# GraphSAGE and message-passing layers over a graph with edge attributes

A Trainium2 kernel in Tile, and a series of changes to it. Each change is traced through the code, then its result is given.

The fast path finds where each slot of edges begins with `near_samples`, `gather_behind` and `first_edges`, fetches the edges by indirect DMA, and turns them into one-hot operands on VectorE. TensorE multiplies these into PSUM `pair` tiles, ScalarE writes the counts into adjacency tiles of tag `a`, and the tiles are stored in `adj8[j]`. Node features in `res` are split into three BF16 terms in `parts`, and `aggregate` multiplies adjacency blocks with them for the SAGE layers and the three message layers. Small PSUM results go through `psm`, which has one slot each for the tags `tr` and `lin`, while `spare` and `room` lend bytes of `parts[1]` and `ext` to the build phase. Tracked accesses to each tile give the semaphores, and `pin` marks the instructions whose place in the order matters.

## The inputs

The reference program's inputs, by name, type and shape:

~~~text
x: float32 [6250, 64]
src: int32 [200000]
dst: int32 [200000]
edge_attr_16: float32 [200000, 16]
L0_gnn_W_l1: float32 [128, 64]
L0_gnn_b_l1: float32 [128]
L0_gnn_W_r1: float32 [128, 64]
L0_gnn_W_l2: float32 [64, 128]
L0_gnn_b_l2: float32 [64]
L0_gnn_W_r2: float32 [64, 128]
L1_gnn_W0: float32 [64, 144]
L1_gnn_b0: float32 [64]
L1_gnn_W1: float32 [64, 144]
L1_gnn_b1: float32 [64]
L1_gnn_W2: float32 [64, 144]
L1_gnn_b2: float32 [64]
L1_gnn_g0: float32 [64]
L1_gnn_be0: float32 [64]
L1_gnn_g1: float32 [64]
L1_gnn_be1: float32 [64]
~~~

## The kernel

This version passes the check below. Parts that the changes do not touch are left out, as marked.

~~~python
import math
from contextlib import ExitStack
import numpy as np
import concourse.bass as bass
import concourse.tile as tile
from concourse import mybir
from concourse.masks import make_identity
from concourse._compat import with_exitstack
F32 = mybir.dt.float32
F16 = mybir.dt.float16
BF16 = mybir.dt.bfloat16
F8 = mybir.dt.float8e3
I32 = mybir.dt.int32
AF = mybir.ActivationFunctionType
ALU = mybir.AluOpType
AX = mybir.AxisListType
PSUM = bass.MemoryType.PSUM
DRAM = bass.MemoryType.DRAM
P = 128
TW = 512
SHIFT = 9
LATER = float(TW)
EPS = 1e-5
NGRP = 7
@with_exitstack
def general_path(ctx: ExitStack, tc: tile.TileContext, x, src, dst, ea, W_l1, b_l1, W_r1, W_l2, b_l2, W_r2,
               W0, b0, W1, b1, W2, b2, g0, be0, g1, be1, out):
    nc = tc.nc
    N, D = x.shape
    E, EC = ea.shape
    H1 = W_l1.shape[0]
    NB = -(-N // P)
    NPAD = NB * P
    NT = -(-N // TW)
    LASTB = N - (NB - 1) * P
    EXT = EC + 1
    NCH = E // P
    TAIL = E - NCH * P
    GC = 22
    NG = NCH // GC
    assert NG * GC == NCH and GC % 2 == 0 and 0 < TAIL <= P and NB % NGRP == 0
    SPARE = NT * NPAD * TW
    NEL = SPARE + 2 * P
    def tw(j):
        return min(TW, NPAD - j * TW)
    dram = ctx.enter_context(tc.tile_pool(name="dram", bufs=1, space=DRAM))
    adj = dram.tile([NEL, 1], F32, name="adj")
    adj_v = adj[0:SPARE, :].rearrange("(j i p w) o -> j p i (w o)", j=NT, p=P, w=TW)
    const = ctx.enter_context(tc.tile_pool(name="const", bufs=1))
    ident = const.tile([P, P], F32, name="ident")
    make_identity(nc, ident)
    x1 = const.tile([P, NB, D], F32, name="x1")
    cnt = const.tile([D, NPAD], F32, name="cnt")
    eas = const.tile([P, NB, EXT], F32, name="eas")
    eps_t = const.tile([P, 1], F32, name="eps_t")
    nc.vector.memset(eps_t, EPS)
    one_row = const.tile([1, P], F32, name="one_row")
    nc.vector.memset(one_row, 1.0)
    wl1T = const.tile([D, H1], F32, name="wl1T")
    wr1T = const.tile([D, H1], F32, name="wr1T")
    wl2T = const.tile([H1, D], F32, name="wl2T")
    wr2T = const.tile([H1, D], F32, name="wr2T")
    bl1 = const.tile([H1, 1], F32, name="bl1")
    bl2 = const.tile([1, D], F32, name="bl2")
# ... lines 65 to 67 left out
    with tc.tile_pool(name="wload", bufs=2) as wp, tc.tile_pool(name="wps", bufs=2, space=PSUM) as wps:
        def transposed(to, of):
            p = wps.tile([P, P], F32, name="wtr")
            k, m = of.shape
            nc.tensor.transpose(p[:m, :k], of, ident[:k, :k])
            nc.vector.tensor_copy(to, p[:m, :k])
        for to, w in ((wl1T, W_l1), (wr1T, W_r1), (wl2T, W_l2), (wr2T, W_r2)):
            t = wp.tile(list(w.shape), F32, name=f"w_{w.shape[0]}")
            nc.scalar.dma_start(t, w)
            transposed(to, t)
        for n, (w, b) in enumerate(((W0, b0), (W1, b1), (W2, b2))):
            t = wp.tile([D, 2 * D + EXT], F32, name="w_cat")
            nc.scalar.dma_start(t[:, : 2 * D + EC], w)
            nc.scalar.dma_start(t[:, 2 * D + EC :], b.rearrange("(p o) -> p o", o=1))
            catT.append(const.tile([2 * D, D], F32, name=f"catT{n}"))
            srcT.append(const.tile([D, D], F32, name=f"srcT{n}"))
            extT.append(const.tile([EXT, D], F32, name=f"extT{n}"))
# ... lines 85 to 87 left out
        for n, (g, be) in enumerate(((g0, be0), (g1, be1))):
            gam.append(const.tile([D, 1], F32, name=f"gam{n}"))
            bet.append(const.tile([D, 1], F32, name=f"bet{n}"))
            nc.scalar.dma_start(gam[n], g.rearrange("(p o) -> p o", o=1))
            nc.scalar.dma_start(bet[n], be.rearrange("(p o) -> p o", o=1))
    with tc.tile_pool(name="edge", bufs=1) as ep, tc.tile_pool(name="ework", bufs=3) as ew, \
            tc.tile_pool(name="eps1", bufs=1, space=PSUM) as ps1, \
            tc.tile_pool(name="eps2", bufs=3, space=PSUM) as ps2:
        NC1 = NCH + 1
        ids = {}
        with tc.tile_pool(name="prep", bufs=1) as pp:
            ints = {}
            for nm, a in (("dst", dst), ("src", src)):
                t = pp.tile([P, NC1], I32, name=nm + "_i")
# ... lines 102 to 105 left out
                ids[nm] = ep.tile([P, NC1], F32, name=nm + "_f")
                nc.vector.tensor_copy(ids[nm], t)
            for nm, v, op in (("lo", P - 1, ALU.bitwise_and), ("hi", 7, ALU.logical_shift_right)):
                t = pp.tile([P, NC1], I32, name="part", bufs=2)
                nc.vector.tensor_single_scalar(t, ints["dst"], v, op)
                ids[nm] = ep.tile([P, NC1], F32, name=nm + "_f")
                nc.vector.tensor_copy(ids[nm], t)
            where = ep.tile([P, NC1], I32, name="where")
            t = pp.tile([P, NC1], I32, name="part", bufs=2)
            row = pp.tile([P, NC1], F32, name="row")
# ... lines 116 to 120 left out
            t = pp.tile([P, NC1], I32, name="part", bufs=2)
            nc.vector.tensor_single_scalar(t, ints["dst"], TW - 1, ALU.bitwise_and)
            nc.vector.tensor_tensor(where, where, t, ALU.bitwise_or)
        ZW = NPAD
        with tc.tile_pool(name="zero", bufs=1) as zp:
            zero = zp.tile([P, ZW], F32, name="zero")
# ... lines 127 to 139 left out
        spare = ep.tile([P, GC], I32, name="spare")
        nc.gpsimd.iota(spare, pattern=[[0, GC // 2], [P, 2]], base=SPARE, channel_multiplier=1)
        order = ep.tile([P, 2, 2 * P], F32, name="order")
# ... lines 143 to 146 left out
        iota_lo = ep.tile([P, P], F32, name="iota_lo")
        nc.gpsimd.iota(iota_lo, pattern=[[1, P]], base=0, channel_multiplier=0,
                       allow_small_or_imprecise_dtypes=True)
        iota_hi = ps1.tile([P, 64], F32, name="iota_hi")
        nc.vector.tensor_copy(iota_hi, iota_lo[:, :64])
        sums = ps1.tile([P, 2, 512], F32, name="sums")
        HA = (NB + 1) // 2
# ... lines 154 to 156 left out
        def attributes(attr, c, n):
            lo = ew.tile([P, P], F32, name="lo")
            nc.vector.tensor_scalar(lo[:n], iota_lo[:n], ids["lo"][:n, c : c + 1], None, ALU.is_equal)
            rhs = ew.tile([P, NB, EXT], F32, name="rhs")
# ... lines 161 to 169 left out
        def equal_edges(acc, col, c, k, n):
            rows = ps2.tile([P, 2, 2, P], F32, name="rows")
# ... lines 172 to 176 left out
            for i in range(k):
                eq = ew.tile([P, 2 * P], F32, name="eq")
                eq2 = ew.tile([P, 2 * P], F32, name="eq2")
# ... lines 180 to 185 left out
        def scatter(acc, c0, m, n):
            first = ew.tile([P, GC], I32, name="first")
            nc.vector.tensor_single_scalar(first[:n, :m], acc[:n, :m], LATER, ALU.is_lt)
            idx = ew.tile([P, GC], I32, name="idx")
            nc.vector.tensor_copy(idx[:n, :m], spare[:n, :m])
            nc.vector.copy_predicated(idx[:n, :m], first[:n, :m], where[:n, c0 : c0 + m])
            for i in range(m):
# ... lines 193 to 199 left out
                for other in pairs[-2] if len(pairs) > 1 else ():
                    tc.add_manual_dep(st.ins, other.ins.name, after, reason="the same elements of A")
                pairs[-1].append(st)
        for g in range(NG):
            c0 = g * GC
            attr = ew.tile([P, GC, EC], F32, name="attr")
            nc.sync.dma_start(attr, ea_main[:, c0 : c0 + GC, :])
            acc = ew.tile([P, GC], F32, name="acc")
# ... lines 208 to 212 left out
        attr = ew.tile([P, GC, EC], F32, name="attr")
        nc.sync.dma_start(attr[:TAIL, 0, :], ea[NCH * P :, :])
        acc = ew.tile([P, GC], F32, name="acc")
# ... lines 216 to 221 left out
    ap_ = ctx.enter_context(tc.tile_pool(name="adjt", bufs=3))
    work = ctx.enter_context(tc.tile_pool(name="work", bufs=2))
    psa = ctx.enter_context(tc.tile_pool(name="psa", bufs=2, space=PSUM))
    psm = ctx.enter_context(tc.tile_pool(name="psm", bufs=3, space=PSUM))
    def aggregate(nodes, j):
        w = tw(j)
        m = nodes.shape[2]
        agg = psa.tile([P, TW], F32, name="agg")
        for g in range(NB // NGRP):
            a = ap_.tile([P, NGRP, TW], F32, name="a")
            eng = nc.sync if g % 2 == 0 else nc.scalar
            eng.dma_start(a[:, :, :w], adj_v[j, :, g * NGRP : (g + 1) * NGRP, :w])
            for i in range(NGRP):
                b = g * NGRP + i
                nc.tensor.matmul(agg[:m, :w], nodes[:, b, :], a[:, i, :w], start=(b == 0), stop=(b == NB - 1))
        return agg
    def layer_norm(y, v, nb):
        s = work.tile([P, 4], F32, name="ln_s")
        q = work.tile([P, 4], F32, name="ln_q")
        sq = work.tile([P, 4, D], F32, name="ln_sq")
        nc.vector.tensor_reduce(s[:, :nb], v, AX.X, ALU.add)
        nc.vector.tensor_single_scalar(s[:, :nb], s[:, :nb], 1.0 / D, ALU.mult)
        nc.vector.tensor_sub(v, v, s[:, :nb].unsqueeze(2).to_broadcast([P, nb, D]))
        nc.scalar.activation(sq[:, :nb, :], v, AF.Square)
        nc.vector.tensor_reduce(q[:, :nb], sq[:, :nb, :], AX.X, ALU.add)
        nc.scalar.activation(q[:, :nb], q[:, :nb], AF.Sqrt, bias=eps_t, scale=1.0 / D)
        nc.vector.reciprocal(q[:, :nb], q[:, :nb])
        nc.vector.tensor_mul(y, v, q[:, :nb].unsqueeze(2).to_broadcast([P, nb, D]))
    def to_features(to, nodes, b0, nb):
        f = nodes.shape[2]
        t = psm.tile([P, 4, P], F32, name="tr")
        for i in range(nb):
            nc.tensor.transpose(t[:f, i, :], nodes[:, b0 + i, :], ident)
        nc.scalar.copy(to[:, b0 * P : (b0 + nb) * P], t[:f, :nb, :].rearrange("f i p -> f (i p)"))
    with tc.tile_pool(name="sage", bufs=1) as sp:
        xc = sp.tile([P, NB, 2 * D], F32, name="xc")
        xT = sp.tile([D, NPAD], F32, name="xT")
        h1T = sp.tile([H1, NPAD], F32, name="h1T")
        z = sp.tile([P, NB, D], F32, name="z")
# ... lines 261 to 266 left out
        def mean(agg, j):
            w = tw(j)
            inv = work.tile([D, TW], F32, name="inv")
            nc.vector.tensor_single_scalar(inv[:, :w], cnt[:, j * TW : j * TW + w], 1.0, ALU.max)
            nc.vector.reciprocal(inv[:, :w], inv[:, :w])
            m = work.tile([D, TW], F32, name="mean")
            nc.vector.tensor_mul(m[:, :w], agg[:D, :w], inv[:, :w])
            return m
        for j in range(NT):
# ... lines 276 to 280 left out
            ph = psm.tile([P, TW], F32, name="lin")
# ... lines 282 to 284 left out
            pz = psm.tile([P, 4, P], F32, name="tr")
# ... lines 286 to 288 left out
        for j in range(NT):
# ... lines 290 to 293 left out
            po = psm.tile([P, 4, P], F32, name="tr")
# ... lines 295 to 298 left out
            v = work.tile([P, 4, D], F32, name="v")
            nc.vector.tensor_add(v[:, :nb, :], po[:, :nb, :D], xc[:, bs : bs + nb, :D])
            layer_norm(x1[:, bs : bs + nb, :], v[:, :nb, :], nb)
    with tc.tile_pool(name="mp", bufs=1) as mp:
        hT = mp.tile([D, NPAD], F32, name="hT")
        rT = mp.tile([D, NPAD], F32, name="rT")
        ext = mp.tile([EXT, NPAD], F32, name="ext")
        h = mp.tile([P, NB, D], F32, name="h")
# ... lines 307 to 310 left out
        for n in range(3):
            if n < 2:
                stats = work.tile([D, NT, nc.vector.BN_STATS_DIM], F32, name="stats")
            for j in range(NT):
# ... lines 315 to 317 left out
                both = work.tile([2 * D, TW], F32, name="both")
                nc.vector.scalar_tensor_tensor(both[:D, :w], cnt[:, s], 1.0, hT[:, s], ALU.add, ALU.mult)
                nc.scalar.copy(both[D:, :w], agg[:D, :w])
                pm = psm.tile([P, TW], F32, name="lin")
# ... lines 322 to 329 left out
                t = psm.tile([P, 4, P], F32, name="tr")
                for i in range(nb):
                    nc.tensor.transpose(t[:, i, :D], rT[:, (bs + i) * P : (bs + i + 1) * P], ident[:D, :D])
                v = work.tile([P, 4, D], F32, name="v")
                nc.vector.tensor_add(v[:, :nb, :], t[:, :nb, :D], x1[:, bs : bs + nb, :])
                y = work.tile([P, 4, D], F32, name="y")
# ... lines 336 to 343 left out
            mv = work.tile([D, nc.vector.BN_AGGR_DIM], F32, name="mv")
            nc.vector.bn_aggr(mv, stats.rearrange("p j s -> p (j s)"))
            sc = work.tile([D, 2], F32, name="sc")
# ... lines 347 to 351 left out
            for j in range(NT):
# ... lines 353 to 355 left out
                t = psm.tile([P, 4, P], F32, name="tr")
# ... lines 357 to 360 left out
NONE = 8191
NSMP = 4
SEARCH = ((0, 1, -1, -1), (1, 5, -1, 0), (5, 11, 1, 2), (11, 16, 3, 4), (16, 99, 5, 6))
MAXW = 10
EAG = 32
HOT = 16
RUN = 2048
def expected(N, E, a, b):
    return E * (math.sqrt(min(b, N) / N) - math.sqrt(min(a, N) / N))
def slots_for(m):
    return math.ceil((m + 5 * math.sqrt(m) + 1) / P)
# ... lines 372 to 405 left out
def gnn_kernel(ctx: ExitStack, tc: tile.TileContext, x, src, dst, ea, W_l1, b_l1, W_r1, W_l2, b_l2, W_r2,
# ... lines 407 to 409 left out
    N, D = x.shape
    E, EC = ea.shape
    H1 = W_l1.shape[0]
    NB = -(-N // P)
    NPAD = NB * P
    NT = -(-N // TW)
    LASTB = N - (NB - 1) * P
    EP = max(p for p in range(1, P + 1) if E % (p * NSMP) == 0)
    EC1 = E // EP
    GAP = EC1 // NSMP
    def tw(j):
        return min(TW, NPAD - j * TW)
# ... lines 422 to 428 left out
    NS = len(table)
    R = -(-NS // P)
# ... lines 431 to 438 left out
    PADE = P * (max(max(k for _, _, k in ws) for ws in wins) + 1)
    PADE = max(PADE, P * EAG)
    PADE = -(-PADE // 64) * 64
# ... lines 442 to 449 left out
    NSUB = len(subs)
# ... lines 451 to 458 left out
    dram = ctx.enter_context(tc.tile_pool(name="fdram", bufs=1, space=DRAM))
    ends = [dram.tile([E + PADE, 1], I32, name=f"ends{i}") for i in range(2)]
    adj8 = [dram.tile([P, NB * tw(j)], mybir.dt.uint8, name=f"adj8_{j}") for j in range(NT)]
    ok_t = None
    with ExitStack() as fast:
        const = fast.enter_context(tc.tile_pool(name="fconst", bufs=1))
        ident = const.tile([P, P], F32, name="ident")
        make_identity(nc, ident)
        eps_t = const.tile([P, 1], F32, name="eps_t")
        nc.vector.memset(eps_t, EPS)
        res = const.tile([P, NB, D], F32, name="res")
        ext = const.tile([P, NPAD], F32, name="ext")
        cnt = const.tile([P, NB], F32, name="cnt")
        inv = const.tile([P, NB], F32, name="inv")
        parts = [const.tile([P, NB, 3 * D + 2], BF16, name="parts0"), const.tile([P, NB, 3 * D], BF16, name="parts1")]
        cks = const.tile([P, 4], F32, name="cks")
        apool = fast.enter_context(tc.tile_pool(name="fadj", bufs=3))
        work = fast.enter_context(tc.tile_pool(name="fwork", bufs=2))
        psm = fast.enter_context(tc.tile_pool(name="fpsm", bufs=1, space=PSUM))
        w1s = const.tile([P, H1], F32, name="w1s")
        w2s = const.tile([H1, 2 * D], F32, name="w2s")
        bl1 = const.tile([H1, 1], F32, name="bl1")
        bl2 = const.tile([P, D], F32, name="bl2")
        catT, maps, extT, gam, bet = [], [], [], [], []
        for n in range(3):
            if n == 0:
                catT.append(const.tile([2 * D, D], F32, name="catT"))
            else:
                maps.append(const.tile([D, 2 * D], F32, name=f"maps{n}"))
            extT.append(const.tile([P, D], F32, name=f"extT{n}"))
            nc.vector.memset(extT[n], 0.0)
        def load_weights():
            def transposed(to, of, at=0):
                p = psm.tile([P, P], F32, name="tr")
                k, m = of.shape
                pin(nc.tensor.transpose(p[:m, :k], of, ident[:k, :k]))
                nc.scalar.copy(to, p[:m, :k])
            def load(to, of):
                load.turn = not load.turn
                pin((nc.sync if load.turn else nc.scalar).dma_start(to, of))
            load.turn = False
            load(bl1, b_l1.rearrange("(p o) -> p o", o=1))
            load(bl2, b_l2.rearrange("(o d) -> o d", o=1).to_broadcast([P, D]))
            for to, w in ((w1s[:D, :], W_l1), (w1s[D:, :], W_r1), (w2s[:, :D], W_l2), (w2s[:, D:], W_r2)):
                t = spare(w.shape[1])[: w.shape[0], :]
                load(t, w)
                transposed(to, t)
            for n, (w, b) in enumerate(((W0, b0), (W1, b1), (W2, b2))):
                t = spare(2 * D + 3 * EC)[:D, :]
                for r in range(3):
                    load(t[:, 2 * D + r * EC: 2 * D + (r + 1) * EC], w[:, 2 * D:])
                load(t[:, : 2 * D], w[:, : 2 * D])
                load(extT[n][D: D + 1, :], b.rearrange("(o d) -> o d", o=1))
                if n == 0:
                    transposed(catT[0], t[:, : 2 * D])
                else:
                    transposed(maps[n - 1][:, D:], t[:, : D])
                    transposed(maps[n - 1][:, : D], t[:, D: 2 * D])
                transposed(extT[n][: 3 * EC, :], t[:, 2 * D:])
            for n, (g, be) in enumerate(((g0, be0), (g1, be1))):
                gam.append(const.tile([D, 1], F32, name=f"gam{n}"))
                bet.append(const.tile([D, 1], F32, name=f"bet{n}"))
                load(gam[n], g.rearrange("(p o) -> p o", o=1))
                load(bet[n], be.rearrange("(p o) -> p o", o=1))
        def one_hots(to, keys, iota):
            g, n = to.shape[1:]
            nc.vector.tensor_tensor(
                to.rearrange("p g (h two) -> p g h two", two=2),
                iota[:, :n].rearrange("p (h two) -> p h two", two=2).unsqueeze(1).to_broadcast([P, g, n // 2, 2]),
                keys.unsqueeze(2).to_broadcast([P, g, n // 2, 2]), ALU.is_equal)
        def split(to, v, nb, hold=lambda i: i):
            r = work.tile([P, 4, D], F32, name="sp_r")
            hold(nc.scalar.copy(to[:, :, 0:D], v))
            hold(nc.vector.tensor_sub(r[:, :nb, :], v, to[:, :, 0:D]))
            nc.scalar.copy(to[:, :, D:2 * D], r[:, :nb, :])
            nc.vector.tensor_sub(r[:, :nb, :], r[:, :nb, :], to[:, :, D:2 * D])
            nc.vector.tensor_copy(to[:, :, 2 * D:3 * D], r[:, :nb, :])
        def view(a, j):
            w = tw(j)
            return a[:, : NB * w].rearrange("p (i w) -> p i w", w=w).bitcast(F8)
        def aggregate(psa, pt, tiles, n, src_first=False, feed=None, terms=None, sources=range(NB)):
            views = [view(a, j) for a, j in tiles]
            sums = [psa.tile([P, 4, TW // 2], F32, name="agg") for _ in tiles]
            blocks = [(k, i) for k, (_, j) in enumerate(tiles) for i in range(tw(j) // P)]
            def product(k, i, b):
                nc.tensor.matmul(sums[k][:, i, :n], views[k][:, b, i * P: (i + 1) * P], pt[:, b, :n],
                                 start=(b == sources[0] and terms is None and not (src_first and i % 2)), stop=(b == sources[-1]),
                                 skip_group_check=src_first or terms is not None)
            def term(k, i):
                if terms is not None:
                    at = tiles[k][1] * TW + i * P
                    nc.tensor.matmul(sums[k][:, i, : terms[1].shape[1]], terms[0][:, at: at + P], terms[1],
                                     start=not (src_first and i % 2), stop=False, skip_group_check=True)
# ... lines 552 to 563 left out
            return sums
        def add_parts(to, ps, nb):
            nc.vector.tensor_reduce(to, ps[:, :nb, : 3 * D].rearrange("p b (r d) -> p b d r", r=3), AX.X, ALU.add)
        def load_adj(j):
            a = apool.tile([P, NB * TW], mybir.dt.uint8, name="a")
            eng = nc.sync if j % 2 == 0 else nc.scalar
            eng.dma_start(a[:, : NB * tw(j)], adj8[j])
            return a
        def layer_norm(y, v, nb):
            s = work.tile([P, 4], F32, name="ln_s")
            q = work.tile([P, 4], F32, name="ln_q")
            sq = work.tile([P, 4, D], F32, name="sp_r")
            nc.vector.tensor_reduce(s[:, :nb], v, AX.X, ALU.add)
            nc.vector.tensor_single_scalar(s[:, :nb], s[:, :nb], 1.0 / D, ALU.mult)
            nc.vector.tensor_sub(v, v, s[:, :nb].unsqueeze(2).to_broadcast([P, nb, D]))
            nc.scalar.activation(sq[:, :nb, :], v, AF.Square)
            nc.vector.tensor_reduce(q[:, :nb], sq[:, :nb, :], AX.X, ALU.add)
            nc.scalar.activation(q[:, :nb], q[:, :nb], AF.Sqrt, bias=eps_t, scale=1.0 / D)
            nc.vector.reciprocal(q[:, :nb], q[:, :nb])
            nc.vector.tensor_mul(y, v, q[:, :nb].unsqueeze(2).to_broadcast([P, nb, D]))
        def transposed_tile(nd, nb):
            t = psm.tile([P, 4, P], F32, name="tr")
            for i in range(nb):
                nc.tensor.transpose(t[:, i, :], nd[:, i, :], ident)
            mx = work.tile([P, TW], F32, name="mx")
            nc.scalar.copy(mx[:, : nb * P], t[:, :nb, :].rearrange("f i p -> f (i p)"))
            return mx
        def first_layer(psa1, a, j):
            w, s = tw(j), slice(j * TW, j * TW + tw(j))
            nb, bs = w // P, j * TW // P
            ps, = aggregate(psa1, parts[0], [(a, j)], 3 * D + 1)
            c, ic = cnt[:, bs: bs + nb], inv[:, bs: bs + nb]
            nc.vector.tensor_copy(c, ps[:, :nb, 3 * D])
            nc.vector.tensor_single_scalar(ic, c, 1.0, ALU.max)
            nc.vector.reciprocal(ic, ic)
            nd = work.tile([P, 4, P], F32, name="nd")
            own_x = nc.scalar.copy(nd[:, :nb, D:], res[:, bs: bs + nb, :])
            if j == order[0][0]:
                pin(own_x)
            add_parts(nd[:, :nb, :D], ps, nb)
            nc.vector.tensor_mul(nd[:, :nb, :D], nd[:, :nb, :D], ic.unsqueeze(2).to_broadcast([P, nb, D]))
            mx = transposed_tile(nd, nb)
            ph = psm.tile([P, TW], F32, name="lin")
            nc.tensor.matmul(ph[:, :w], w1s, mx[:, :w], start=True, stop=True)
            h1 = work.tile([H1, TW], F32, name="h1")
            nc.scalar.activation(h1[:, :w], ph[:, :w], AF.Relu, bias=bl1)
            pz = psm.tile([P, 4, P], F32, name="tr")
            for i in range(nb):
                nc.tensor.matmul(pz[:, i, :], h1[:, i * P: (i + 1) * P], w2s, start=True, stop=True)
            z = work.tile([P, 4, D], F32, name="z")
# ... lines 614 to 616 left out
        with ExitStack() as bld:
            ep = bld.enter_context(tc.tile_pool(name="edge", bufs=1))
            tab = ep.tile([P, 3, R + 1], F32, name="tab")
            etab = ep.tile([P, 3, NSUB], F32, name="etab")
            start_i = ep.tile([P, R + 1], I32, name="start_i")
            esub_i = ep.tile([P, NSUB], I32, name="esub_i")
            esub_f = ep.tile([P, 2, NSUB], F32, name="esub_f")
            rel = ep.tile([P, NSUB, EAG], F16, name="rel")
            iota = ep.tile([P, 512], F16, name="iota")
# ... lines 626 to 628 left out
            pp = slots.enter_context(tc.tile_pool(name="prep", bufs=1))
            ew = slots.enter_context(tc.tile_pool(name="ework", bufs=2))
            hot = slots.enter_context(tc.tile_pool(name="hot", bufs=3))
            psd = slots.enter_context(tc.tile_pool(name="psd", bufs=2, space=PSUM))
            psa1 = slots.enter_context(tc.tile_pool(name="fpsa1", bufs=1, space=PSUM))
            room = ext.bitcast(mybir.dt.uint8)
            most = max(min(b, R + 1) - a for a, b, *_ in SEARCH)
            size = 2 * NSMP * P * most
            less = [room[:EP, i * size: (i + 1) * size].bitcast(BF16).rearrange("p (q s) -> p q s", q=NSMP) for i in range(2)]
            assert R < 23 and max(2 * size, size + 4 * NSUB * EAG) <= 4 * NPAD - 2 * P * (R + 1) and 2 * NSUB * EAG <= size
            free = [parts[1].rearrange("p b c -> p (b c)").bitcast(F32)]
            def spare(n):
                k = free[0].shape[1] - n
                t, free[0] = free[0][:, k:], free[0][:, :k]
                return t
            smp = pp.tile([EP, NSMP], I32, name="smp")
            thr = room[:EP, 4 * NPAD - 2 * P * (R + 1):].bitcast(mybir.dt.int16)
# ... lines 646 to 648 left out
            nc.sync.dma_start(smp, dst.rearrange("(p q c) -> p q c", p=EP, q=NSMP)[:, :, 0])
            nc.scalar.dma_start(thr[:, :early], t_ap[:, :early].to_broadcast([EP, early]))
            for end, of, eng in ((ends[0], dst, nc.sync), (ends[1], src, nc.scalar)):
                eng.dma_start(end[0: E, :].rearrange("(p c) o -> p (c o)", p=80), of.rearrange("(p c) -> p c", p=80))
            nc.scalar.dma_start(tab, c_dram.ap() if hasattr(c_dram, "ap") else c_dram)
            nc.gpsimd.memset(pad[:, 0, :], NONE)
            nc.gpsimd.memset(pad[:, 1, :], 0)
            one = pp.tile([P, 1], BF16, name="one")
            nc.gpsimd.memset(one, 1.0)
            for end, i in zip(ends, range(2)):
                pin(nc.scalar.dma_start(end[E:, :].rearrange("(p c) o -> p (c o)", p=64), pad[:64, i, :]))
            nc.gpsimd.memset(parts[0][:, :, 3 * D: 3 * D + 1], 1.0)
            smf = pp.tile([EP, NSMP], F32, name="smf")
            nc.vector.tensor_copy(smf, smp)
            def load_x():
                pin(nc.vector.memset(res[:, NB - 1, :], 0.0))
                pin(nc.vector.memset(res[:, :, 0:1], 0.0))
                pin(nc.sync.dma_start(res[:, : NB - 1, :], x[0: (NB - 1) * P, :].rearrange("(b p) d -> p b d", p=P)))
                pin(nc.sync.dma_start(res[:LASTB, NB - 1, :], x[(NB - 1) * P:, :]))
            blks = [spare(GAP).bitcast(I32) for _ in range(most)]
            junk = spare(GAP // 2).bitcast(BF16)
            assert free[0].shape[1] >= (order[0][0] * TW + TW) // P * 3 * D // 2 and first_slot[4] > SEARCH[-1][3] * P
            near = pp.tile([P, R + 1], F32, name="near")
            pos = pp.tile([P, R + 1], I32, name="pos")
            c2 = pp.tile([P, R + 1], F32, name="c2")
            def near_samples(g):
                t0, t1 = SEARCH[g][0], min(SEARCH[g][1], R + 1)
                s, n = slice(t0, t1), (t1 - t0) * P
                for q in range(NSMP):
                    pin(nc.vector.tensor_scalar(less[g % 2][:, q, :n], thr[:, t0 * P: t1 * P],
                                                smf[:, q: q + 1], None, ALU.is_gt))
                c1 = psm.tile([P, R + 1], F32, name="lin")
                for t in range(t0, t1):
                    for q in range(NSMP):
                        nc.tensor.matmul(c1[:, t: t + 1], less[g % 2][:, q, (t - t0) * P: (t - t0 + 1) * P], one[:EP, :],
                                         start=(q == 0), stop=(q == NSMP - 1))
                pin(nc.vector.tensor_scalar(near[:, s], c1[:, s], -1.0, 0.0, ALU.add, ALU.max))
                pin(nc.vector.tensor_single_scalar(pos[:, s], near[:, s], float(GAP), ALU.mult))
            def gather_behind(g):
                for t in range(SEARCH[g][0], min(SEARCH[g][1], R + 1)):
                    pin(nc.gpsimd.indirect_dma_start(
                        out=blks[t % most], out_offset=None, in_=dst.rearrange("(e o) -> e o", o=1),
                        in_offset=bass.IndirectOffsetOnAxis(ap=pos[:, t: t + 1], axis=0)))
            def first_edges(g):
                t0, t1 = SEARCH[g][0], min(SEARCH[g][1], R + 1)
                s = slice(t0, t1)
                for t in range(t0, t1):
                    pin(nc.vector.tensor_scalar(junk, blks[t % most], tab[:, 0, t: t + 1], None,
                                                ALU.is_lt, ALU.add, accum_out=c2[:, t: t + 1]))
                nc.vector.scalar_tensor_tensor(near[:, s], near[:, s], float(GAP), c2[:, s], ALU.mult, ALU.add)
                nc.vector.tensor_add(near[:, s], near[:, s], tab[:, 1, s])
                pin(nc.vector.tensor_copy(start_i[:, s], near[:, s]))
            def first_attributes():
                stp = psm.tile([P, P], F32, name="lin")
                nc.tensor.transpose(stp, near[:, R: R + 1].to_broadcast([P, P]), ident)
                es = esub_f[:, 0, :]
                nc.vector.tensor_tensor(es, stp[:, :NSUB], etab[:, 0, :], ALU.min)
                nc.vector.tensor_add(es, es, etab[:, 1, :])
                nc.vector.tensor_copy(esub_i, es)
                nc.vector.tensor_sub(esub_f[:, 1, :], stp[:, :NSUB], es)
            def split_x(c0, c1):
                for b in range(c0 * 4, min(c1 * 4, NB), 4):
                    nb = min(4, NB - b)
                    split(parts[0][:, b: b + nb, :], res[:, b: b + nb, :], nb, pin)
            cols, fetched = {}, {}
            def fetch(t):
                fetched[t] = rows = ew.tile([P, 2, P], I32, name="rows")
                for end, i in zip(ends, range(2)):
                    pin(nc.gpsimd.indirect_dma_start(
                        out=rows[:, i, :], out_offset=None, in_=end[:, :],
                        in_offset=bass.IndirectOffsetOnAxis(ap=start_i[:, t: t + 1], axis=0)))
            def columns(t):
                rows = fetched.pop(t)
                hi = ew.tile([P, P], I32, name="hi")
                key = ew.tile([P, 2, P], F32, name="key")
                pin(nc.vector.tensor_single_scalar(hi, rows[:, 1, :], 7, ALU.logical_shift_right))
                nc.vector.scalar_tensor_tensor(key[:, 0, :], rows[:, 0, :], float(NB), hi, ALU.mult, ALU.add)
                nc.vector.scalar_tensor_tensor(key[:, 1, :], hi, -float(P), rows[:, 1, :], ALU.mult, ALU.add)
                nc.vector.tensor_scalar(key[:, 0, :], key[:, 0, :], tab[:, 2, t: t + 1], 2000.0, ALU.subtract, ALU.min)
                kp = psm.tile([P, 2, P], F32, name="lin")
                for i in range(2):
                    nc.tensor.transpose(kp[:, i, :], key[:, i, :], ident)
                k2 = ew.tile([P, 2, P, 2], F16, name="k2")
                nc.scalar.copy(k2, kp.unsqueeze(3).to_broadcast([P, 2, P, 2]))
                cols[t] = k2, {}
                cols.pop(t - 2, None)
            def on_slot(slot):
                t, c = divmod(slot, P)
                if c == (32 if t == 0 else 0):
# ... lines 738 to 748 left out
                    gather_dst(t)
                if c == (96 if t == 0 else 64) and t + 1 < R:
                    columns(t + 1)
                if t == 0 and 48 <= c and c % HOT == 0:
                    n = -(-NB // 4)
                    split_x((c - 48) // HOT * n // 5, (c - 32) // HOT * n // 5)
            near_samples(0)
            gather_behind(0)
            near_samples(1)
            load_weights()
            first_edges(0)
            fetch(0)
            gather_behind(1)
            columns(0)
            load_x()
            pin(nc.sync.dma_start(thr[:, early:], t_ap[:, early:].to_broadcast([EP, P * (R + 1) - early])))
            pin(nc.sync.dma_start(etab, e_dram.ap() if hasattr(e_dram, "ap") else e_dram))
            def lo_hot(t, c):
                k2, made = cols[t]
                if c // HOT not in made:
                    lo = hot.tile([P, HOT, P], BF16, name="lo")
                    one_hots(lo, k2[:, 1, c // HOT * HOT: (c // HOT + 1) * HOT, :], iota)
                    made[c // HOT] = lo
                return made[c // HOT][:, c % HOT, :]
            built = {}
            def build(u):
                j, ws, last_step = order[u]
                if j not in built:
                    built[j] = apool.tile([P, NB * TW], mybir.dt.uint8, name="a")
# ... lines 778 to 799 left out
                for e, (slot, wc, bank, col, first, last) in enumerate(todo):
# ... lines 801 to 804 left out
                    if i == 0:
                        rhs = hot.tile([P, RUN], BF16, name="rhs")[:, : g * wp].rearrange("p (g n) -> p g n", n=wp)
                        one_hots(rhs, cols[t][0][:, 0, c: c + g, :], iota)
                    if bank % 2 == 0 and first and col == 0:
                        pair = psd.tile([P, 2, 512], F32, name="pair")
# ... lines 810 to 814 left out
                    if len(of) == 2 and of[0][1] == of[1][1]:
                        (o, nd), _ = of
                        nc.scalar.activation(
                            av[:, :, o: o + 2 * nd].rearrange("p h (two d) -> p h two d", two=2),
                            pair[:, :, : nd * NB].rearrange("p two (d h) -> p h two d", h=NB), AF.Copy, saturate=False)
                    else:
                        for two, (o, nd) in enumerate(of):
                            nc.scalar.activation(av[:, :, o: o + nd],
                                                 pair[:, two, : nd * NB].rearrange("p (d h) -> p h d", h=NB),
                                                 AF.Copy, saturate=False)
                if not last_step:
                    return None
                nc.sync.dma_start(adj8[j], a[:, : NB * tw(j)])
                return a
            ids = room[:, size: size + 4 * NSUB * EAG].bitcast(I32).rearrange("p (i g) -> p i g", g=EAG)
            pen = room[:, : 2 * NSUB * EAG].bitcast(F16).rearrange("p (i g) -> p i g", g=EAG)
            def gather_dst(t, first=SEARCH[-1][3] + 1, n=36):
                if t == first:
                    nc.gpsimd.memset(ids, 0)
                for i in range(max((t - first) * n, 0), min(max((t - first + 1) * n, 0), NSUB)):
                    g = subs[i][2]
                    nc.sync.dma_start(ids[:, i, :g], dst[bass.ds(start_of(i), P * g)].rearrange("(p c) -> p c", p=P))
            def start_of(i):
                return nc.values_load(esub_i[0:1, i: i + 1], engines=[mybir.EngineType.SP], min_val=0, max_val=E - subs[i][2] * P,
                                      skip_runtime_bounds_check_because="the position is a sum of counts and was clamped")
            def relative_dst():
                def each(v):
                    return v.unsqueeze(2).to_broadcast([P, NSUB, EAG])
                f = ids.bitcast(F32)
                nc.vector.tensor_tensor(pen, iota[:, :EAG].unsqueeze(1).to_broadcast([P, NSUB, EAG]),
                                        each(esub_f[:, 1, :]), ALU.is_lt)
                pin(nc.vector.tensor_tensor(f, ids, each(etab[:, 2, :]), ALU.subtract))
                nc.vector.scalar_tensor_tensor(rel, pen, -8192.0, f, ALU.mult, ALU.add)
            def attributes(todo):
                for i in todo:
                    b, c, g = subs[i]
                    if c == 0:
                        attributes.ps = psb.tile([P, 512], F32, name="bank")
                    ps = attributes.ps
                    e32 = ew.tile([P, EAG, EC], F32, name="e32", bufs=3)
                    nc.sync.dma_start(e32[:, :g, :], ea[bass.ds(start_of(i), P * g), :].rearrange("(p c) f -> p c f", p=P))
                    d2 = ew.tile([P, EAG, 2], F16, name="e_d2")
# ... lines 857 to 863 left out
                    for q in range(g):
                        if q % HOT == 0:
                            oh = hot.tile([P, HOT, P], BF16, name="lo")
# ... lines 867 to 884 left out
            psa = fast.enter_context(tc.tile_pool(name="fpsa", bufs=2, space=PSUM))
            psb = bld.enter_context(tc.tile_pool(name="psb", bufs=2, space=PSUM))
# ... lines 887 to 889 left out
            ew = bld.enter_context(tc.tile_pool(name="awork", bufs=2))
            hot = bld.enter_context(tc.tile_pool(name="ahot", bufs=2))
            lhss = [ew.tile([P, EAG, P], BF16, name=f"lhs{k}", bufs=1) for k in range(2)]
# ... lines 893 to 895 left out
            selfl = ew.tile([P, 1], F32, name="selfl", bufs=1)
# ... lines 897 to 902 left out
            for j in range(NT):
# ... lines 904 to 907 left out
                v = work.tile([P, 4, D], F32, name="z")
# ... lines 909 to 918 left out
            ones = work.tile([P, P], F32, name="h1")
            nc.vector.memset(ones, 1.0)
            tot = psm.tile([P, TW], F32, name="lin")
            nc.tensor.matmul(tot[:, 0:2], ones, cks[:, 0:2], start=True, stop=True)
            bad = work.tile([P, 4], F32, name="bad")
# ... lines 924 to 926 left out
            ok_d = dram.tile([1, 1], I32, name="ok_d")
            ok_i = const.tile([P, 1], I32, name="ok_i")
            nc.vector.tensor_copy(ok_i, bad[:, 2:3])
            nc.sync.dma_start(ok_d, ok_i[0:1, :])
        mp = fast.enter_context(tc.tile_pool(name="fmp", bufs=1))
        hr = mp.tile([D, NPAD], F32, name="hr")
        own = mp.tile([P, NB, D], F32, name="own")
        ok_s = mp.tile([1, 1], I32, name="ok_s")
        psu = fast.enter_context(tc.tile_pool(name="fpsu", bufs=2, space=PSUM))
        nc.sync.dma_start(ok_s, ok_d)
        nc.vector.tensor_single_scalar(inv, cnt, 1.0, ALU.add)
        def next_input(n, b, sc, pt):
            nb, s = min(4, NB - b), slice(b * P, min(b + 4, NB) * P)
            y = work.tile([D, TW], F32, name="h1")
            nc.scalar.activation(y[:, : nb * P], hr[:, s], AF.Relu, bias=sc[:, 1:2], scale=sc[:, 0:1])
            u = psu.tile([P, 4, P], F32, name="u")
            for i in range(nb):
                nc.tensor.matmul(u[:, i, :], y[:, i * P: (i + 1) * P], maps[n - 1], start=True, stop=True)
            split(pt[:, b: b + nb, : 3 * D], u[:, :nb, :D], nb)
            o = own[:, b: b + nb, :]
            nc.vector.tensor_mul(o, u[:, :nb, D:], inv[:, b: b + nb].unsqueeze(2).to_broadcast([P, nb, D]))
            nc.vector.tensor_add(o, o, u[:, :nb, :D])
        def statistics(j, stats):
            valid = min(tw(j), N - j * TW)
            nc.vector.bn_stats(stats[:, j, :], hr[:, j * TW: j * TW + valid])
        def first_message(j, ps, stats):
# ... lines 953 to 955 left out
            nd = work.tile([P, 4, P], F32, name="nd")
# ... lines 957 to 960 left out
            pm = psm.tile([P, TW], F32, name="lin")
# ... lines 962 to 965 left out
        def message_layer(n, j, ps, stats):
            w, s = tw(j), slice(j * TW, j * TW + tw(j))
            nb, bs = w // P, j * TW // P
            v = work.tile([P, 4, D], F32, name="z")
            add_parts(v[:, :nb, :], ps, nb)
            nc.vector.tensor_add(v[:, :nb, :], v[:, :nb, :], own[:, bs: bs + nb, :])
            if n < 2:
                t = psm.tile([P, 4, P], F32, name="tr")
# ... lines 974 to 979 left out
            y = work.tile([P, 4, D], F32, name="z")
# ... lines 981 to 987 left out
        for n in range(3):
            pt = parts[n % 2]
            terms = (ext, extT[n]) if n else None
            stats = work.tile([D, NT, nc.vector.BN_STATS_DIM], F32, name="stats") if n < 2 else None
            first = [(load_adj(j), j) for j in range(2)]
            def feed(b):
                if n and b % 4 == 0:
                    if b == 0:
                        next_input(n, 0, sc, pt)
                    if b + 4 < NB:
                        next_input(n, b + 4, sc, pt)
            def message(j, ps):
                if n == 0:
                    first_message(j, ps, stats)
                else:
                    message_layer(n, j, ps, stats)
# ... lines 1004 to 1011 left out
            mv = work.tile([D, nc.vector.BN_AGGR_DIM], F32, name="mv")
            nc.vector.bn_aggr(mv, stats.rearrange("p j s -> p (j s)"))
            sc = work.tile([D, 2], F32, name="sc")
# ... lines 1015 to 1023 left out
_INS = ['x', 'src', 'dst', 'edge_attr_16', 'L0_gnn_W_l1', 'L0_gnn_b_l1', 'L0_gnn_W_r1', 'L0_gnn_W_l2', 'L0_gnn_b_l2',
        'L0_gnn_W_r2', 'L1_gnn_W0', 'L1_gnn_b0', 'L1_gnn_W1', 'L1_gnn_b1', 'L1_gnn_W2', 'L1_gnn_b2', 'L1_gnn_g0',
        'L1_gnn_be0', 'L1_gnn_g1', 'L1_gnn_be1']
_OUTS = [((6250, 64), 'float32')]
def kernel(**inputs):
# ... lines 1029 to 1035 left out
    for name in _INS:
        a = _np.ascontiguousarray(inputs[name])
        arrays[f"in_{name}_dram"] = a
        args.append(nc.dram_tensor(f"in_{name}_dram", a.shape, _mybir.dt.from_np(a.dtype), kind="ExternalInput").ap())
    for i, (shape, dtype) in enumerate(_OUTS):
        dt = _mybir.dt.from_np(_np.dtype(dtype))
        args.append(nc.dram_tensor(f"out_{i}_dram", shape, dt, kind="ExternalOutput").ap())
# ... lines 1043 to 1048 left out
~~~

## The check

Each version is built for the chip and then run in the instruction-level simulator with its race detector on. The run must end, and the outputs must be finite and agree with the reference within bounds. A version can fail by a data race (a PSUM bank conflict among them), a semaphore race, a deadlock, NaN or inf, wrong values, a read of memory that it has not written, or a refusal by the build. The simulator fills memory that was never written with NaN and refuses most reads of bytes that still belong to an earlier tile. Tile gives a tile its slot at its first write; tiles of one tag take their slots in the order in which the code first writes them, while other ready work may be reordered; a deadlock over slots is found when the kernel is built.

## Change 1, to the kernel above

~~~diff
--- before.py
+++ after.py
@@ -506,9 +506,9 @@
             for n, (w, b) in enumerate(((W0, b0), (W1, b1), (W2, b2))):
                 t = spare(2 * D + 3 * EC)[:D, :]
                 for r in range(3):
-                    load(t[:, 2 * D + r * EC: 2 * D + (r + 1) * EC], w[:, 2 * D:])
-                load(t[:, : 2 * D], w[:, : 2 * D])
-                load(extT[n][D: D + 1, :], b.rearrange("(o d) -> o d", o=1))
+                    nc.sync.dma_start(t[:, 2 * D + r * EC: 2 * D + (r + 1) * EC], w[:, 2 * D:])
+                nc.sync.dma_start(t[:, : 2 * D], w[:, : 2 * D])
+                nc.sync.dma_start(extT[n][D: D + 1, :], b.rearrange("(o d) -> o d", o=1))
                 if n == 0:
                     transposed(catT[0], t[:, : 2 * D])
                 else:
@@ -518,8 +518,8 @@
             for n, (g, be) in enumerate(((g0, be0), (g1, be1))):
                 gam.append(const.tile([D, 1], F32, name=f"gam{n}"))
                 bet.append(const.tile([D, 1], F32, name=f"bet{n}"))
-                load(gam[n], g.rearrange("(p o) -> p o", o=1))
-                load(bet[n], be.rearrange("(p o) -> p o", o=1))
+                nc.sync.dma_start(gam[n], g.rearrange("(p o) -> p o", o=1))
+                nc.sync.dma_start(bet[n], be.rearrange("(p o) -> p o", o=1))
         def one_hots(to, keys, iota):
             g, n = to.shape[1:]
             nc.vector.tensor_tensor(
~~~

The change issues the loads of `W0`–`W2`, `b0`–`b2`, `gam` and `bet` as plain `nc.sync.dma_start` calls in place of `load`, which pins and alternates `nc.sync` with `nc.scalar`. Two things are to be checked: whether each unpinned load into `t` and `extT[n]` stays ordered with that memory's other accesses, and whether the pinned transposes taking `tr` slots can still be scheduled without a cycle.

`spare` cuts its columns off the end of `free[0]` and shortens it, so every `t` is a range that no other call, nor `blks` or `junk`, received. For each `n` four DMAs fill `t`, three behind column `2 * D` and one in `t[:, : 2 * D]`; the transposes in `transposed` read it. `extT[n]` is zeroed by `nc.vector.memset`, its row `D` (64) is then loaded, and `nc.scalar.copy` fills rows `: 3 * EC` (0 to 47). The Trainium skill's page "DMA: Bandwidth & Descriptors" says that a completion semaphore, and not a shared queue, orders a DMA. Those semaphores come from the tracked accesses, which each call records before `pin` could receive its result, so each pair stays ordered.

`psm` has `bufs=1`, so tag `tr` has one slot, and `transposed` runs 4 + 2 + 3 + 3 = 12 times. Each transpose waits for its loads and for the preceding `nc.scalar.copy(to, p[:m, :k])`. The loads take no rotating slot, and the copy waits for its own transpose and, for `extT[n]`, the memset. Every wait points to an earlier line, so no circle closes.

Verdict: it passes the check.

Result: the version passed the check.

## Change 2, on top of change 1

This one passes the check and is taken as given; later changes start from it.

~~~diff
--- before.py
+++ after.py
@@ -491,18 +491,15 @@
             def transposed(to, of, at=0):
                 p = psm.tile([P, P], F32, name="tr")
                 k, m = of.shape
-                pin(nc.tensor.transpose(p[:m, :k], of, ident[:k, :k]))
+                nc.tensor.transpose(p[:m, :k], of, ident[:k, :k])
                 nc.scalar.copy(to, p[:m, :k])
-            def load(to, of):
-                load.turn = not load.turn
-                pin((nc.sync if load.turn else nc.scalar).dma_start(to, of))
-            load.turn = False
-            load(bl1, b_l1.rearrange("(p o) -> p o", o=1))
-            load(bl2, b_l2.rearrange("(o d) -> o d", o=1).to_broadcast([P, D]))
+            nc.sync.dma_start(bl1, b_l1.rearrange("(p o) -> p o", o=1))
+            nc.sync.dma_start(bl2, b_l2.rearrange("(o d) -> o d", o=1).to_broadcast([P, D]))
             for to, w in ((w1s[:D, :], W_l1), (w1s[D:, :], W_r1), (w2s[:, :D], W_l2), (w2s[:, D:], W_r2)):
                 t = spare(w.shape[1])[: w.shape[0], :]
-                load(t, w)
+                nc.sync.dma_start(t, w)
                 transposed(to, t)
+            load_x()
             for n, (w, b) in enumerate(((W0, b0), (W1, b1), (W2, b2))):
                 t = spare(2 * D + 3 * EC)[:D, :]
                 for r in range(3):
@@ -526,10 +523,10 @@
                 to.rearrange("p g (h two) -> p g h two", two=2),
                 iota[:, :n].rearrange("p (h two) -> p h two", two=2).unsqueeze(1).to_broadcast([P, g, n // 2, 2]),
                 keys.unsqueeze(2).to_broadcast([P, g, n // 2, 2]), ALU.is_equal)
-        def split(to, v, nb, hold=lambda i: i):
+        def split(to, v, nb):
             r = work.tile([P, 4, D], F32, name="sp_r")
-            hold(nc.scalar.copy(to[:, :, 0:D], v))
-            hold(nc.vector.tensor_sub(r[:, :nb, :], v, to[:, :, 0:D]))
+            nc.scalar.copy(to[:, :, 0:D], v)
+            nc.vector.tensor_sub(r[:, :nb, :], v, to[:, :, 0:D])
             nc.scalar.copy(to[:, :, D:2 * D], r[:, :nb, :])
             nc.vector.tensor_sub(r[:, :nb, :], r[:, :nb, :], to[:, :, D:2 * D])
             nc.vector.tensor_copy(to[:, :, 2 * D:3 * D], r[:, :nb, :])
@@ -597,9 +594,7 @@
             nc.vector.tensor_single_scalar(ic, c, 1.0, ALU.max)
             nc.vector.reciprocal(ic, ic)
             nd = work.tile([P, 4, P], F32, name="nd")
-            own_x = nc.scalar.copy(nd[:, :nb, D:], res[:, bs: bs + nb, :])
-            if j == order[0][0]:
-                pin(own_x)
+            nc.scalar.copy(nd[:, :nb, D:], res[:, bs: bs + nb, :])
             add_parts(nd[:, :nb, :D], ps, nb)
             nc.vector.tensor_mul(nd[:, :nb, :D], nd[:, :nb, :D], ic.unsqueeze(2).to_broadcast([P, nb, D]))
             mx = transposed_tile(nd, nb)
@@ -656,15 +651,15 @@
             one = pp.tile([P, 1], BF16, name="one")
             nc.gpsimd.memset(one, 1.0)
             for end, i in zip(ends, range(2)):
-                pin(nc.scalar.dma_start(end[E:, :].rearrange("(p c) o -> p (c o)", p=64), pad[:64, i, :]))
+                nc.sync.dma_start(end[E:, :].rearrange("(p c) o -> p (c o)", p=64), pad[:64, i, :])
             nc.gpsimd.memset(parts[0][:, :, 3 * D: 3 * D + 1], 1.0)
             smf = pp.tile([EP, NSMP], F32, name="smf")
             nc.vector.tensor_copy(smf, smp)
             def load_x():
-                pin(nc.vector.memset(res[:, NB - 1, :], 0.0))
+                nc.vector.memset(res[:, NB - 1, :], 0.0)
                 pin(nc.vector.memset(res[:, :, 0:1], 0.0))
-                pin(nc.sync.dma_start(res[:, : NB - 1, :], x[0: (NB - 1) * P, :].rearrange("(b p) d -> p b d", p=P)))
-                pin(nc.sync.dma_start(res[:LASTB, NB - 1, :], x[(NB - 1) * P:, :]))
+                nc.sync.dma_start(res[:, : NB - 1, :], x[0: (NB - 1) * P, :].rearrange("(b p) d -> p b d", p=P))
+                nc.sync.dma_start(res[:LASTB, NB - 1, :], x[(NB - 1) * P:, :])
             blks = [spare(GAP).bitcast(I32) for _ in range(most)]
             junk = spare(GAP // 2).bitcast(BF16)
             assert free[0].shape[1] >= (order[0][0] * TW + TW) // P * 3 * D // 2 and first_slot[4] > SEARCH[-1][3] * P
@@ -709,7 +704,7 @@
             def split_x(c0, c1):
                 for b in range(c0 * 4, min(c1 * 4, NB), 4):
                     nb = min(4, NB - b)
-                    split(parts[0][:, b: b + nb, :], res[:, b: b + nb, :], nb, pin)
+                    split(parts[0][:, b: b + nb, :], res[:, b: b + nb, :], nb)
             cols, fetched = {}, {}
             def fetch(t):
                 fetched[t] = rows = ew.tile([P, 2, P], I32, name="rows")
@@ -721,7 +716,7 @@
                 rows = fetched.pop(t)
                 hi = ew.tile([P, P], I32, name="hi")
                 key = ew.tile([P, 2, P], F32, name="key")
-                pin(nc.vector.tensor_single_scalar(hi, rows[:, 1, :], 7, ALU.logical_shift_right))
+                nc.vector.tensor_single_scalar(hi, rows[:, 1, :], 7, ALU.logical_shift_right)
                 nc.vector.scalar_tensor_tensor(key[:, 0, :], rows[:, 0, :], float(NB), hi, ALU.mult, ALU.add)
                 nc.vector.scalar_tensor_tensor(key[:, 1, :], hi, -float(P), rows[:, 1, :], ALU.mult, ALU.add)
                 nc.vector.tensor_scalar(key[:, 0, :], key[:, 0, :], tab[:, 2, t: t + 1], 2000.0, ALU.subtract, ALU.min)
@@ -755,14 +750,13 @@
             near_samples(0)
             gather_behind(0)
             near_samples(1)
-            load_weights()
             first_edges(0)
             fetch(0)
             gather_behind(1)
             columns(0)
-            load_x()
-            pin(nc.sync.dma_start(thr[:, early:], t_ap[:, early:].to_broadcast([EP, P * (R + 1) - early])))
-            pin(nc.sync.dma_start(etab, e_dram.ap() if hasattr(e_dram, "ap") else e_dram))
+            load_weights()
+            nc.sync.dma_start(thr[:, early:], t_ap[:, early:].to_broadcast([EP, P * (R + 1) - early]))
+            nc.sync.dma_start(etab, e_dram.ap() if hasattr(e_dram, "ap") else e_dram)
             def lo_hot(t, c):
                 k2, made = cols[t]
                 if c // HOT not in made:
@@ -826,7 +820,7 @@
                     return None
                 nc.sync.dma_start(adj8[j], a[:, : NB * tw(j)])
                 return a
-            ids = room[:, size: size + 4 * NSUB * EAG].bitcast(I32).rearrange("p (i g) -> p i g", g=EAG)
+            ids = room[:, 2 * size: 2 * size + 4 * NSUB * EAG].bitcast(I32).rearrange("p (i g) -> p i g", g=EAG)
             pen = room[:, : 2 * NSUB * EAG].bitcast(F16).rearrange("p (i g) -> p i g", g=EAG)
             def gather_dst(t, first=SEARCH[-1][3] + 1, n=36):
                 if t == first:
~~~

## Change 3, on top of change 2

~~~diff
--- before.py
+++ after.py
@@ -499,7 +499,6 @@
                 t = spare(w.shape[1])[: w.shape[0], :]
                 nc.sync.dma_start(t, w)
                 transposed(to, t)
-            load_x()
             for n, (w, b) in enumerate(((W0, b0), (W1, b1), (W2, b2))):
                 t = spare(2 * D + 3 * EC)[:D, :]
                 for r in range(3):
@@ -626,7 +625,11 @@
             hot = slots.enter_context(tc.tile_pool(name="hot", bufs=3))
             psd = slots.enter_context(tc.tile_pool(name="psd", bufs=2, space=PSUM))
             psa1 = slots.enter_context(tc.tile_pool(name="fpsa1", bufs=1, space=PSUM))
+            scratch = apool.tile([P, NB * TW], mybir.dt.uint8, name="a")
             room = ext.bitcast(mybir.dt.uint8)
+            cmb = scratch[:EP, : 4 * EC1].bitcast(I32)
+            sr = scratch[:EP, 4 * EC1: 8 * EC1].bitcast(I32)
+            thr = scratch[:EP, 8 * EC1: 8 * EC1 + 4 * P * (R + 1)].bitcast(F32)
             most = max(min(b, R + 1) - a for a, b, *_ in SEARCH)
             size = 2 * NSMP * P * most
             less = [room[:EP, i * size: (i + 1) * size].bitcast(BF16).rearrange("p (q s) -> p q s", q=NSMP) for i in range(2)]
@@ -820,7 +823,7 @@
                     return None
                 nc.sync.dma_start(adj8[j], a[:, : NB * tw(j)])
                 return a
-            ids = room[:, 2 * size: 2 * size + 4 * NSUB * EAG].bitcast(I32).rearrange("p (i g) -> p i g", g=EAG)
+            ids = room[:, size: size + 4 * NSUB * EAG].bitcast(I32).rearrange("p (i g) -> p i g", g=EAG)
             pen = room[:, : 2 * NSUB * EAG].bitcast(F16).rearrange("p (i g) -> p i g", g=EAG)
             def gather_dst(t, first=SEARCH[-1][3] + 1, n=36):
                 if t == first:
~~~

The change removes the `load_x()` call from `load_weights`, adds a `scratch` tile of tag `a` with views `cmb`, `sr` and `thr`, and starts `ids` at `size` again. Two things are to be checked: whether `res` is filled from `x` before `split_x` and `first_layer` read it, and whether `scratch` leaves `build` the `apool` slots it needs.

`load_x` holds the two memsets of `res` and the two `nc.sync.dma_start` calls that bring in `x`. In the version it starts from, its call stood in `load_weights`, between the two weight loops, and the diff deletes that line. The printed start-up sequence runs from `near_samples(0)` through `columns(0)`, `load_weights()` and the DMAs into `thr` and `etab`, with no call of `load_x`; a `def` alone emits nothing.

The reader follows in `on_slot`: at `t == 0` and `c` = 48, with `n` = 13, it calls `split_x(0, 2)`. The first `split` there runs `nc.scalar.copy(to[:, :, 0:D], v)` with `v` = `res[:, 0:4, :]`. None of these elements has been written, and this copy prepares the `parts[0]` that `first_layer` aggregates.

`scratch` has tag `a` in `apool`, `bufs=3`. A slot is granted at a tile's first write. `cmb` and `sr` are names new with this diff, which writes neither, and `thr` is rebound to a view of `room` before its loads, so `build` keeps three slots. The break is in `res`, where a chip would compute on leftover bytes in place of `x`.

Verdict: it reads memory that it has not written, or goes out of bounds.

Result: the version read memory that it had not written, or went out of bounds.

~~~text
RuntimeError: Attempt to read data for sbuf tensor res_82 (id: 8) accessed memory that's uninitialized
~~~

## Change 4, on top of change 2

~~~diff
--- before.py
+++ after.py
@@ -656,7 +656,6 @@
             smf = pp.tile([EP, NSMP], F32, name="smf")
             nc.vector.tensor_copy(smf, smp)
             def load_x():
-                nc.vector.memset(res[:, NB - 1, :], 0.0)
                 pin(nc.vector.memset(res[:, :, 0:1], 0.0))
                 nc.sync.dma_start(res[:, : NB - 1, :], x[0: (NB - 1) * P, :].rearrange("(b p) d -> p b d", p=P))
                 nc.sync.dma_start(res[:LASTB, NB - 1, :], x[(NB - 1) * P:, :])
@@ -820,7 +819,7 @@
                     return None
                 nc.sync.dma_start(adj8[j], a[:, : NB * tw(j)])
                 return a
-            ids = room[:, 2 * size: 2 * size + 4 * NSUB * EAG].bitcast(I32).rearrange("p (i g) -> p i g", g=EAG)
+            ids = room[:, size: size + 4 * NSUB * EAG].bitcast(I32).rearrange("p (i g) -> p i g", g=EAG)
             pen = room[:, : 2 * NSUB * EAG].bitcast(F16).rearrange("p (i g) -> p i g", g=EAG)
             def gather_dst(t, first=SEARCH[-1][3] + 1, n=36):
                 if t == first:
~~~

The change removes the memset of `res[:, NB - 1, :]` from `load_x` and starts `ids` at byte `size` of `room` instead of `2 * size`. Two things are to be checked: whether every element of `res` that `split_x` and `first_layer` read is written first, including rows of block `NB - 1` from `LASTB` on, and whether `ids` overwrites no part of `less[1]` still to be read.

With `N` = 6250, `NB` is 49 and `LASTB` is 6250 - 48 * 128 = 106. `load_x` now writes `res` three times: `res[:, :, 0:1]` by memset, blocks 0 to 47 by the first DMA, and `res[:LASTB, NB - 1, :]` by the second. Rows 106 to 127 of block 48 therefore get column 0 only; 22 * 63 = 1386 elements stay unwritten.

At `t == 0` and `c` = 112, `n` is 13 and `on_slot` calls `split_x(10, 13)`, which visits `b` = 40, 44 and 48. For `b` = 48, `nb` is 1, and `nc.scalar.copy(to[:, :, 0:D], v)` reads `res[:, 48:49, :]` over all 128 partitions, the unwritten rows included.

`ids` now shares bytes with `less[1]`, both views of `ext`, so tracked accesses order them. `gather_dst` first writes `ids` at `t == first`, which is 7, one past the last entry 6 of `SEARCH`, and the printed assert keeps `size + 4 * NSUB * EAG` below `thr`. The fault is the block-48 read. On a chip leftover bits would enter `product`, which contracts over all 128 rows, and a NaN among them would survive a zero weight.

Verdict: it reads memory that it has not written, or goes out of bounds.

Result: the version read memory that it had not written, or went out of bounds.

~~~text
RuntimeError: Attempt to read data for sbuf tensor res_82 (id: 8) accessed memory that's partially uninitialized
~~~
